# A change to a kernel

A Trainium2 kernel in Tile. Each change is traced through the code before it is run; then its result is given, and at the end why.

## The inputs

From the reference program:

~~~python
kernel_name = 'mk_decoder_preln_d1_seqx_r8_5a46d4'
~~~

The reference program's inputs, by name, type and shape:

~~~text
x: float32 [32, 128, 128]
ctx_1024: float32 [32, 128, 128]
L0_attn_W_attn: float32 [384, 128]
L0_attn_b_attn: float32 [384]
L0_attn_W_proj: float32 [128, 128]
L0_attn_b_proj: float32 [128]
L0_xattn_Wk: float32 [128, 128]
L0_xattn_Wv: float32 [128, 128]
L0_xattn_bv: float32 [128]
L0_xattn_Wq: float32 [128, 128]
L0_xattn_bq: float32 [128]
L0_xattn_Wo: float32 [128, 128]
L0_xattn_bo: float32 [128]
L0_ffn_router_w: float32 [8, 128]
L0_ffn_w_gate: float32 [8, 128, 256]
L0_ffn_w_up: float32 [8, 128, 256]
L0_ffn_w_down: float32 [8, 256, 128]
L0_ffn_sw_gate: float32 [128, 256]
L0_ffn_sw_up: float32 [128, 256]
L0_ffn_sw_down: float32 [256, 128]
L0_ffn_gate_w: float32 [1, 128]
~~~

## The kernel

This version passes the check below. Parts that the changes do not touch are left out, as marked.

~~~python
from contextlib import ExitStack
import concourse.bass as bass
import concourse.tile as tile
from concourse import mybir
from concourse.masks import make_identity
from concourse._compat import with_exitstack
FP = mybir.dt.float32
AF = mybir.ActivationFunctionType
ALU = mybir.AluOpType
AX = mybir.AxisListType
P = 128
NB = 4
NH = 16
HD = 8
NE = 8
FF = 256
EPS = 1e-5
TOP = 2
# ... lines 19 to 25 stand in the diff
LAY = 96
WID = 3 * LAY + P
S_BUFS = 3
# ... lines 29 to 34 stand in the diff
    def __init__(self):
        self.items = []
        self.writers, self.readers = {}, {}
        self.pools = {}
# ... lines 39 to 41 left out
    def tile(self, key, group, bufs, make):
        self.pools[key] = (group, bufs, make)
    def add(self, engine, cost, rank, fn, r=(), w=(), late=None, claims=()):
        n = len(self.items)
        after = set()
        for key in r:
            after.update(self.writers.get(key, ()))
        for key in w:
            after.update(self.readers.get(key, ()))
        for key in w:
            if key in r or self.readers.get(key):
                self.writers[key] = []
                self.readers[key] = []
            self.writers.setdefault(key, []).append(n)
        for key in r:
            if key not in w:
                self.readers.setdefault(key, []).append(n)
        late = self.LATE[engine] if late is None else late
        keys = tuple(sorted(set(r) | set(w) | set(claims), key=str))
        place, rank = rank if isinstance(rank, tuple) else (rank, rank)
        self.items.append((engine, cost, rank, fn, after, keys, late, place))
    def emit(self, look=0.25, ahead=12):
# ... lines 64 to 73 left out
        at = [0.0] * len(items)
# ... lines 75 to 78 left out
        taken = set()
# ... lines 80 to 82 left out
        while ready:
# ... lines 84 to 87 left out
            for n in ready:
                engine, cost, rank, fn, after, keys, late, place = items[n]
                t = max(at[n], free.get(engine, 0.0))
                ok = place <= until
                for key in keys:
                    if key in self.pools and key not in taken:
                        group, bufs, _ = self.pools[key]
# ... lines 95 to 112 left out
            engine, cost, rank, fn, after, keys, late, _ = items[n]
            for key in keys:
                if key in self.pools and key not in taken:
                    group, bufs, make = self.pools[key]
# ... lines 117 to 121 left out
            end = t + cost
# ... lines 123 to 175 left out
):
# ... lines 177 to 179 left out
    TC = NB * P
    PSUM = bass.MemoryType.PSUM
    const = ctx.enter_context(tc.tile_pool(name="const", bufs=1))
    keep = ctx.enter_context(tc.tile_pool(name="keep", bufs=1))
    xs = []
    for c in range(NCH):
        xs.append(keep.tile([P, NB, P], FP, tag=f"x{c}", name=f"x{c}"))
    gate_all = keep.tile([P, NCH, NB], FP, tag="gate", name="gate_all")
# ... lines 188 to 191 left out
    def load(shape, src, name, engine=None, dtype=FP):
        t = const.tile(shape, dtype, tag=name, name=name)
        (engine or nc.sync).dma_start(out=t, in_=src)
        return t
    plan = Plan()
    T = plan.t
    I32 = mybir.dt.int32
    U32 = mybir.dt.uint32
    def due(rank, name, shape, src, dtype=FP):
        t = const.tile(shape, dtype, tag=name, name=name)
        plan.own(name, t)
        plan.add("sp", 0.4, rank, lambda: nc.sync.dma_start(out=t, in_=src), w=[name])
        return t
    load_chunk(0)
    wqkv_sb = load([P, 3 * P], wqkvT, "wqkv", nc.scalar)
    b_col = load([P, 3], b_attn.rearrange("(s p) -> p s", p=P), "bcol", nc.scalar)
    rk_sb = load([P, P], rope_k, "ropek", nc.scalar)
    rq_sb = load([P, 4, 4, QB], rope_q, "ropeq", nc.scalar)
    causal_sb = load([P, QB], causal, "causal", nc.scalar)
    for c in range(NCH):
        plan.own(("x", c), xs[c])
        if c:
            plan.add("sp", 0.4, 8 * c - 14, lambda c=c: load_chunk(c), w=[("x", c)])
    perm_sb = due(-7, "perm", [P, P], perm)
    wproj_sb = due(-7, "wproj", [P, P], wprojT)
    bproj_sb = due(-7, "bproj", [P, P], b_proj.partition_broadcast(P))
    wk_sb = due(-6, "wk", [P, P], wk)
    wq_sb = due(-6, "wq", [P, P], wq)
    bq_col = due(-6, "bqcol", [P, 1], bq.rearrange("(p o) -> p o", o=1))
    wv_sb = due(-5, "wv", [P, P], wv)
    wo_sb = due(-5, "wo", [P, P], woT)
    bvx_col = due(-5, "bvxcol", [P, 1], bv.rearrange("(p o) -> p o", o=1))
    bo_sb = due(-5, "bo", [P, P], bo.partition_broadcast(P))
    rw_sb = due(-1, "rw", [P, NE + 1], rwT)
    rank_sb = due(-1, "rank", [P, NE], rank.partition_broadcast(P))
    tri_sb = due(-1, "tri", [P, P], tri)
    ids_sb = due(-1, "ids", [P, NB * NCH, TOP], ids, I32)
# ... lines 229 to 235 stand in the diff
    plan.own("ew", wgu_sb)
    def load_shared():
        nc.sync.dma_start(out=wgu_sb[:, NE, 0, :], in_=sw_gate)
        nc.sync.dma_start(out=wgu_sb[:, NE, 1, :], in_=sw_up)
# ... lines 240 to 242 left out
    plan.add("sp", 1.2, 4, load_shared, w=["sw"])
# ... lines 244 to 247 left out
            out=wd_sb[:, :NE], in_=w_down.rearrange("e (k p) d -> p e k d", p=P)
        )
    plan.add("sp", 1.2, 14, load_experts, w=["ew"])
    dram = ctx.enter_context(tc.tile_pool(name="dram", bufs=1, space=bass.MemoryType.DRAM))
# ... lines 252 to 266 stand in the diff
    warm = const.tile([P, 1], FP, tag="warm", name="warm")
    nc.vector.memset(warm, 0.0)
    nc.scalar.activation(warm, warm, AF.Exp)
    ident = const.tile([P, P], FP, tag="ident", name="ident")
    make_identity(nc, ident)
    mhalf = const.tile([P, NB], FP, tag="mhalf", name="mhalf")
    nc.gpsimd.memset(mhalf, -0.5)
    ones_sb = const.tile([P, P], FP, tag="ones", name="ones_sb")
    nc.gpsimd.memset(ones_sb, 1.0)
    causal_b = causal_sb.unsqueeze(1).unsqueeze(1).to_broadcast([P, 4, 2, QB])
    vbds, prs = [], []
    for n in range(2):
        t = keep.tile([P, NB, 4, 4, QB], FP, tag=f"vbd{n}", name=f"vbd{n}")
        vbds.append(t)
    for n in range(3):
        t = keep.tile([P, 2, WID], FP, tag=f"pr{n}", name=f"pr{n}")
        nc.vector.memset(t, 0.0)
        prs.append(t)
    rank_b = rank_sb.unsqueeze(1).to_broadcast([P, NB, NE])
    def rows(t):
        return t.unsqueeze(1).to_broadcast([P, NB, P])
    att = ExitStack()
    wp = att.enter_context(tc.tile_pool(name="wk", bufs=2))
    sm = att.enter_context(tc.tile_pool(name="sm", bufs=4))
    ps_s = att.enter_context(tc.tile_pool(name="ps_s", bufs=S_BUFS, space=PSUM))
    ps_m = att.enter_context(tc.tile_pool(name="ps_m", bufs=8 - 2 * S_BUFS, space=PSUM))
# ... lines 293 to 305 left out
    def tiles(pool, tag, bufs, shape, home=None):
        home = home or tag
        def of(*at):
            key = (tag, *at)
            name = "_".join(str(k) for k in key)
            plan.tile(
                key, home, bufs,
                lambda: pool.tile(shape, FP, tag=home, name=name, bufs=bufs),
            )
            return key
        return of
    k_st = tiles(sm, "st", 4, [P, NB, 6])
    k_mv = tiles(sm, "mv", 4, [P, NB, 2])
    k_rs = tiles(sm, "rs", 4, [P, NB])
    k_xn = tiles(wp, "xn", 3, [P, NB, P])
    for c in range(NCH):
        tiles(wp, "xn3", 4, [P, TC])(c)
    k_xnT = tiles(wp, "xnT", 3, [P, TC])
    k_pm = tiles(ps_m, "pm", 8 - 2 * S_BUFS, [P, TC])
    k_yr = tiles(wp, "yr", 2, [P, NB, P])
    k_s = tiles(ps_s, "s", S_BUFS, [P, 2, 4 * P])
# ... lines 327 to 333 stand in the diff
    k_pT = tiles(sm, "pT", 4, [P, 2, WID])
    k_rd = tiles(wp, "rd", 2, [P, NB * NH])
    k_rx = tiles(wp, "rx", 1, [P, NB * NH, HD])
    k_rt = tiles(wp, "rt", 1, [P, TC])
    k_rT = tiles(wp, "rT", 1, [P, TC], "rx")
    k_yT = tiles(wp, "yT", 1, [P, TC], "rt")
    k_cr = tiles(wp, "cr", 2, [P, NB, P])
    k_xq = tiles(wp, "xq", 1, [P, TC])
    k_xnm = tiles(sm, "xnm", 2, [P, NB])
    k_xpr = tiles(wp, "xpr", 1, [P, NB, P])
    k_xden = tiles(sm, "xden", 2, [P, NB])
    k_xrd = tiles(sm, "xrd", 2, [P, NB])
    k_xpT = tiles(wp, "xpT", 1, [P, TC])
    k_xcT = tiles(wp, "xcT", 1, [P, TC], "xq")
# ... lines 348 to 355 left out
    def folded(col, col_key, w_key, b_key, nm, rank):
        t, pm = held([P, P], f"bias_{nm}"), k_pm("fold", nm)
# ... lines 358 to 393 left out
    def layernorm(nm, c, rank, xn=None, at=None):
        st, mv, rs = k_st(nm, c), k_mv(nm, c), k_rs(nm, c)
        xn = xn or k_xn(nm, c)
        at = at or (lambda: T[xn])
        def stats():
            for i in range(NB):
                nc.vector.bn_stats(T[st][:, i, :], xs[c][:, i, :])
            for i in range(NB):
                nc.vector.bn_aggr(T[mv][:, i, :], T[st][:, i, :])
        def root():
# ... lines 404 to 424 stand in the diff
        at = at or (lambda: T[src])
# ... lines 426 to 433 stand in the diff
            "pe", 1.1, rank,
            lambda: nc.tensor.matmul(T[pm], lhsT, T[rhs], start=True, stop=True),
            r=[rhs, *also], w=[pm], claims=dst,
        )
        return pm
    def tokens(lhsT, rhs, nm, c, rank, *dst, also=()):
        pm = k_pm(nm, c)
        def go():
            for i in range(NB):
                t = slice(i * P, (i + 1) * P)
                nc.tensor.matmul(T[pm][:, t], T[lhsT][:, t], rhs, start=True, stop=True)
        plan.add("pe", 1.1, rank, go, r=[lhsT, *also], w=[pm], claims=dst)
        return pm
    def self_qkv(c, rank):
        xn = layernorm("a", c, rank)
        plan.add(
            "pool", 1.27, rank + 3,
            lambda: nc.gpsimd.tensor_tensor(xs[c], xs[c], rows(bp_sb), ALU.add),
            r=[("x", c), "bias_p"], w=[("x", c)],
        )
        xnT = k_xnT("a", c)
        transposed(xn, xnT, "ta", c, rank + 1)
# ... lines 456 to 462 stand in the diff
            r=[pq], w=[qT],
        )
        qes = []
        for b in range(NB):
            qe = k_qe(c, b)
            qes.append(qe)
            def widen(b=b, qe=qe):
                nc.gpsimd.tensor_tensor(
                    T[qe],
                    T[qT][:, b].rearrange("p (i q) -> p i q", i=4).unsqueeze(2)
                    .to_broadcast([P, 4, 4, QB]),
                    rq_sb,
# ... lines 475 to 502 stand in the diff
        vb = ("vbd", c % 2)
        for kb in range(4):
            for j in range(4):
                def place(kb=kb, j=j):
                    nc.gpsimd.tensor_copy(
                        T[vb][QB * j : QB * j + QB, :, kb, :, HD * j : HD * j + HD],
# ... lines 509 to 531 stand in the diff
            for i in range(4):
# ... lines 533 to 539 stand in the diff
                    e = slice(LAY * i, LAY * i + QB * (i + 1))
                    nc.scalar.activation(
# ... lines 542 to 550 stand in the diff
        if h == 0:
            return pT
        y = k_pm("y", c, b)
        pTs = (first, pT)
        def values():
            for kb in range(4):
                for g in range(4):
                    src = T[pTs[g // 2]][:, g % 2, P * kb : P * kb + QB]
                    if kb < 3:
                        src = bass.AP(
                            tensor=src.tensor, offset=src.offset,
                            ap=[src.ap[0], [LAY, 4 - kb], [1, QB]],
                        )
                    nc.tensor.matmul(
                        T[y][32 * g : 32 * g + 32, QB * kb : P],
                        T[vb][:, b, kb, g, :],
                        src,
                        start=(kb == 0),
# ... lines 569 to 575 stand in the diff
        )
    def self_out(c, qkv, rank):
# ... lines 578 to 584 stand in the diff
        plan.add(
            "pool", 0.6, rank,
            lambda: nc.gpsimd.tensor_copy(
                T[rx], T[rd].unsqueeze(2).to_broadcast([P, NB * NH, HD])
            ),
            r=[rd], w=[rx],
        )
        plan.add(
            "dve", 0.67, rank, lambda: nc.vector.transpose(T[rt], flat(T[rx])),
# ... lines 594 to 600 stand in the diff
            r=[yr, rT], w=[yT],
        )
        residual(yT, wproj_sb, "o", c, rank, "wproj")
    def residual(lhsT, w, nm, c, rank, key):
        po = tokens(lhsT, w, nm, c, rank, also=[key])
        plan.add(
            "dve", 0.68, rank,
            lambda: nc.vector.tensor_tensor(flat(xs[c]), T[po], flat(xs[c]), ALU.add),
            r=[po, ("x", c)], w=[("x", c)],
        )
    def context(c, rank):
        ct, cr = k_ct(c), k_cr(c)
        plan.add(
            "sp", 0.4, rank,
# ... lines 615 to 617 left out
        plan.add(
            "sp", 0.4, rank,
# ... lines 620 to 625 left out
    def cross(c, rank, xk, xv):
        xn = layernorm("x", c, rank)
        plan.add(
            "pool", 1.27, rank + 2,
            lambda: nc.gpsimd.tensor_tensor(xs[c], xs[c], rows(box_sb), ALU.add),
            r=[("x", c), "bias_o"], w=[("x", c)],
        )
        xnT = k_xnT("x", c)
        transposed(xn, xnT, "tx", c, rank + 1)
# ... lines 635 to 641 stand in the diff
            r=[pq, "bqk"], w=[xq],
        )
        s, nm, pr, den, rd = k_pm("xs", c), k_xnm(c), k_xpr(c), k_xden(c), k_xrd(c)
        def scores():
            for i in range(NB):
                t = slice(i * P, (i + 1) * P)
                nc.tensor.matmul(T[s][:, t], T[xq][:, t], T[xk][:, t], start=True, stop=True)
        plan.add("pe", 1.1, rank + 2, scores, r=[xq, xk], w=[s], claims=[nm, pr, den])
        plan.add(
            "dve", 0.68, rank + 2,
            lambda: nc.vector.tensor_reduce(T[nm], rows4(T[s]), AX.X, ALU.max, negate=True),
            r=[s], w=[nm],
        )
        def exponentials():
            for i in range(NB):
                nc.scalar.activation(
# ... lines 658 to 664 stand in the diff
        )
        xpT, xcT = k_xpT(c), k_xcT(c)
        plan.add(
            "pool", 1.04, rank + 2,
            lambda: nc.gpsimd.tensor_tensor(
                T[pr], T[pr], T[rd].unsqueeze(2).to_broadcast([P, NB, P]), ALU.mult
            ),
            r=[pr, rd], w=[pr],
        )
        transposed(pr, xpT, "tp", c, rank + 3)
        pc = k_pm("xc", c)
        def mix():
            for i in range(NB):
                t = slice(i * P, (i + 1) * P)
                nc.tensor.matmul(
# ... lines 680 to 686 stand in the diff
        tc.add_to_no_dep_group(group, inst.ins)
    def scatter(dst, index, src, group, bound):
        once(
            nc.gpsimd.indirect_dma_start(
                out=dst, out_offset=bass.IndirectOffsetOnAxis(ap=index, axis=0),
                in_=src, in_offset=None, bounds_check=bound, oob_is_err=False,
            ),
            group,
# ... lines 695 to 701 stand in the diff
        transposed(
            xr, ("xn3", c), "tf", c, rank + 1, at=lambda: T[xr][:, :, 0, 0:P]
        )
        pm = k_pm("pl", c)
        def small(nm, *shape, dtype=FP):
            key = (nm, c)
            plan.tile(
                key, nm, 2,
                lambda: sm.tile([P, *shape], dtype, tag=nm, name=f"{nm}_{c}", bufs=2),
            )
            return key
        mx, ex, sd, ri, pb = (
# ... lines 714 to 718 left out
        one, any_ = small("rone", TOP, NB, NE), small("rany", NB, NE)
        at, got = small("rat", NB, NE), small("rgot", TOP, NB, NE)
        place, index = small("rplace", TOP, NB), small("rindex", TOP, NB, dtype=U32)
        def wide(t):
            return t.unsqueeze(2).to_broadcast([P, NB, NE])
        def both(t):
            return t.unsqueeze(1).to_broadcast([P, TOP, NB, NE])
        def logits():
            for i in range(NB):
                nc.tensor.matmul(
# ... lines 729 to 735 stand in the diff
            nc.vector.tensor_reduce(T[mx], pl[:, :, 0:NE], AX.X, ALU.max)
            nc.vector.tensor_tensor(T[ex], pl[:, :, 0:NE], wide(T[mx]), ALU.subtract)
        plan.add("dve", 0.55, rank + 1, shifted, r=[pm], w=[mx, ex, ("gate", c)])
        plan.add(
            "act", 0.2, rank + 2,
            lambda: nc.scalar.activation(gate_all[:, c, :], gate_all[:, c, :], AF.Tanh, scale=0.5),
            r=[("gate", c)], w=[("gate", c)],
        )
        plan.add(
            "pool", 0.2, rank + 2.5,
            lambda: nc.gpsimd.tensor_scalar(
                gate_all[:, c, :], gate_all[:, c, :], 1.0, 0.25, ALU.add, ALU.mult
            ),
            r=[("gate", c)], w=[("gate", c)],
# ... lines 750 to 791 left out
        pr = k_pm("pr", c)
# ... lines 793 to 801 left out
        plan.add("pe", 0.5, rank + 2, ranks, r=[any_, acc, "tri"], w=[pr], claims=[at, got, place, index])
        def weights():
            nc.vector.scalar_tensor_tensor(T[got], T[one], 0.5, both(T[pb]), ALU.mult, ALU.mult)
            nc.vector.tensor_reduce(
                T[xr][:, :, :, P].rearrange("p b s -> p s b"), T[got], AX.X, ALU.add
            )
        plan.add("dve", 0.4, rank + 3, weights, r=[one, pb], w=[got, xr])
        def places():
            nc.vector.tensor_tensor(
                T[at], T[pr][:, 0 : NB * NE].rearrange("p (b e) -> p b e", b=NB),
                first_sb.unsqueeze(1).to_broadcast([P, NB, NE]), ALU.add,
            )
            nc.vector.tensor_tensor(T[got], T[one], both(T[at]), ALU.mult)
            nc.vector.tensor_reduce(T[place], T[got], AX.X, ALU.add)
# ... lines 816 to 822 stand in the diff
        plan.add(
            "pool", 0.25, rank + 2,
            lambda: nc.gpsimd.tensor_copy(
                T[xr][:, :, :, ROW - 1].bitcast(I32), ids_sb[:, NB * c : NB * c + NB, :]
            ),
            r=[xr, "ids"], w=[("xn", c, 2)],
        )
        for i in range(NB):
            for k in range(TOP):
                def send(i=i, k=k):
                    scatter(
                        rows_d[half], T[index][:, k, i : i + 1], T[xr][:, i, k, :],
                        f"rows{int(half)}", all_rows - 1,
# ... lines 836 to 841 left out
    def one_tile(nm, f, shape, dtype=FP, bufs=1):
        plan.tile(
            (nm, f), nm, bufs,
            lambda: sm.tile(shape, dtype, tag=nm, name=f"{nm}_{f}", bufs=bufs),
        )
        return (nm, f)
# ... lines 848 to 850 left out
    nc.vector.memset(base[:, NE : NE + 1], float(CAP * NE))
    nc.vector.memset(upto[:, 0:1], 0.0)
    def tiling(c, f, last, done, rank):
        n, end = STAGES[c], c + 1 == GROUPS[f][1]
        icnt = one_tile("icnt", c, [P, NE], I32)
        full = one_tile("full", c, [P, NE], I32)
        have, cum = one_tile("have", c, [P, NE]), one_tile("cum", c, [P, NE])
# ... lines 858 to 869 stand in the diff
            "pe", 0.2, rank + 2,
            lambda: nc.tensor.matmul(
                T[pn][:, 0:NE], ones_sb, T[last][:, NB, :], start=True, stop=True
            ),
            r=[last], w=[pn], claims=[icnt],
        )
        def amount():
            nc.vector.tensor_scalar(
                T[icnt], T[pn][:, 0:NE], float(P - 1) if end else 0.0, None, ALU.add
            )
        def table():
            wide = [P, n, NE]
            some = T[tcmp][:, 0:n]
            nc.vector.tensor_scalar(T[full], T[icnt], 7, None, ALU.logical_shift_right)
# ... lines 884 to 888 left out
            nc.vector.tensor_tensor(
                some, T[cum].unsqueeze(1).to_broadcast(wide),
                count_sb[:, 0, 0:n].unsqueeze(2).to_broadcast(wide), ALU.is_le,
            )
            nc.vector.tensor_reduce(T[te][:, 0:n], some, AX.X, ALU.add)
            nc.vector.tensor_scalar(T[ei][:, 0:n], T[te][:, 0:n], float(NE - 1), None, ALU.min)
            nc.vector.tensor_tensor(T[step], T[full], T[cum], ALU.subtract)
            nc.vector.scalar_tensor_tensor(
                base[:, 0:NE], T[step], float(P), first_sb, ALU.mult, ALU.add
            )
            nc.vector.tensor_tensor(T[step], base[:, 1:], base[:, 0:NE], ALU.subtract)
            nc.vector.tensor_tensor(
                some, some, T[step].unsqueeze(1).to_broadcast(wide), ALU.mult
            )
            nc.vector.tensor_reduce(T[tt][:, 0:n], some, AX.X, ALU.add)
            nc.vector.scalar_tensor_tensor(
# ... lines 905 to 910 stand in the diff
                if done:
                    nc.vector.tensor_tensor(T[taken], T[taken], T[done], ALU.add)
        more = ([done] if done else []) + ["count", "first"]
        keys = [full, have, cum, step, tcmp, te, tt, ei, oi, "base", "upto"]
        if not end:
            plan.add("dve", 0.18, rank + 2, amount, r=[pn], w=[icnt])
        else:
            npad, ipad = one_tile("npad", f, [P, 2, NE]), one_tile("ipad", f, [P, 2], I32)
            nown, iown = one_tile("nown", f, [P, 2]), one_tile("iown", f, [P, 1], I32)
            ncnt = one_tile("ncnt", f, [P, NE])
            def behind():
                amount()
                nc.vector.tensor_copy(T[ncnt], T[pn][:, 0:NE])
                nc.vector.tensor_tensor(
                    T[npad], T[ncnt].unsqueeze(1).to_broadcast([P, 2, NE]), mine_sb, ALU.mult
# ... lines 926 to 945 left out
            plan.add(
                "sp", 0.4, rank + 2,
                lambda: nc.sync.dma_start(
                    out=T[pad_sb].rearrange("p b k f -> p (b k) f"), in_=pad
# ... lines 950 to 952 left out
            def fill():
                scatter(
                    rows_d[f], T[ipad][:, 1:2].bitcast(U32), T[pad_sb][:, 0, 0, :],
                    f"rows{f}", all_rows - 1,
                )
                scatter(
                    rows_d[f].rearrange("(n s) f -> n (s f)", s=8),
                    T[ipad][:, 0:1].bitcast(U32),
                    T[pad_sb].rearrange("p b k f -> p (b k f)"), f"rows{f}", all_rows // 8 - 1,
                )
            plan.add(
# ... lines 964 to 970 stand in the diff
        g, u = gu
        nc.vector.scalar_tensor_tensor(out, th, 1.0, g, ALU.add, ALU.mult)
        nc.vector.tensor_tensor(out, out, u, ALU.mult)
    def shared(c, rank):
        hs = [k_h(c, 0), k_h(c, 1)]
        for k in range(2):
            s, h = k_s("h", c, k), hs[k]
            f = slice(k * P, (k + 1) * P)
            def into(s=s, f=f):
                for m in range(2):
                    nc.tensor.matmul(
                        T[s][:, m, :], wgu_sb[:, NE, m, f], T["xn3", c], start=True, stop=True
# ... lines 983 to 989 stand in the diff
            plan.add(
                "dve", 1.36, rank,
                lambda s=s, h=h: swish(T[h], (T[s][:, 0, :], T[s][:, 1, :]), T[h]),
                r=[s, h], w=[h],
            )
        po = k_pm("so", c)
        def out_of():
            for i in range(NB):
                for k in range(2):
                    nc.tensor.matmul(
                        T[po][:, i * P : (i + 1) * P], T[hs[k]][:, i * P : (i + 1) * P],
                        wd_sb[:, NE, k, :], start=(k == 0), stop=(k == 1),
                    )
        plan.add("pe", 1.8, rank + 0.5, out_of, r=[*hs, ("gate", c)], w=[po])
        def onto():
            for i in range(NB):
                nc.vector.scalar_tensor_tensor(
# ... lines 1007 to 1013 stand in the diff
    from_sp, from_pe = {}, {}
    def registers(engine, into, tab, c, n, most):
        _, got = nc.values_load_multi_w_load_instructions(
            T[tab][0:1, n : n + 4], engines=[engine], min_val=0, max_val=most,
            skip_runtime_bounds_check_because="the table's entries are bounded by how it is made",
        )
        for k in range(4):
            into[c, n + k] = got[k]
    def experts(c, f, i, tables, rank):
        ei, oi = tables
# ... lines 1024 to 1032 stand in the diff
            plan.add(
                "pe", 0.4, rank - 1,
                lambda: registers(mybir.EngineType.PE, from_pe, ei, c, i, NE - 1),
                r=[ei], w=[("pe", c, i)],
            )
# ... lines 1038 to 1044 stand in the diff
                r=[("rows", f), ("sp", c, q)], w=[xt],
            )
        px, s = k_pm("px", c, i), k_s("e", c, i)
# ... lines 1048 to 1056 stand in the diff
        def into():
            for k in range(2):
                nc.tensor.matmul(
                    T[s][:, k, :], T[xe][:, k, :],
                    wgu_sb[:, bass.ds(from_pe[c, i + k], 1), :, :]
# ... lines 1062 to 1068 stand in the diff
            r=[s], w=[h],
        )
        plan.add(
            "dve", 1.38, rank,
            lambda: swish(T[h], (T[s][:, :, 0:FF], T[s][:, :, FF:]), T[h]),
            r=[s, h], w=[h],
        )
        def turn():
            for k in range(2):
# ... lines 1078 to 1084 stand in the diff
        )
        def out_of():
            for k in range(2):
                for m in range(2):
                    nc.tensor.matmul(
                        T[s][:, k, FF : FF + P], T[h][:, k, m * P : (m + 1) * P],
                        wd_sb[:, bass.ds(from_pe[c, i + k], 1), m, :]
# ... lines 1092 to 1098 stand in the diff
                T[xt][:, :, 0:P], T[s][:, :, FF : FF + P],
                T[xt][:, :, P : P + 1].to_broadcast([P, 2, P]), ALU.mult,
            ),
            r=[s, xt], w=[xt],
        )
        for k in range(2):
            plan.add(
                "pool", 1.27, rank + 0.7,
                lambda k=k: scatter(
                    res_d[f], T[xt][:, k, ROW - 1 : ROW].bitcast(U32), T[xt][:, k, 0:P],
                    f"res{f}", NOWHERE - 1,
                ),
                r=[xt], w=[("res", f)], late=2.2,
            )
    def gather(c, rank):
        f, at = int(c >= GROUPS[1][0]), c * TC
# ... lines 1115 to 1121 stand in the diff
                    .rearrange("(t k b) d -> t k b d", k=TOP, b=NB)[:, k],
                ),
                r=[("res", f)], w=[z], late=3.0,
            )
            plan.add(
                "dve", 0.6, rank,
                lambda z=z: nc.vector.tensor_tensor(xs[c], xs[c], rows4(T[z]), ALU.add),
# ... lines 1129 to 1135 stand in the diff
            r=[("x", c)],
        )
    END = 2 * NB * NCH
    for c in range(NCH):
        n0 = c * NB * 2
        qkv = self_qkv(c, n0 - 8)
        xkv = context(c, n0 - 6)
        for b in range(NB):
            first = None
            for h in range(2):
                first = heads(c, b, h, qkv, n0 + 2 * b + h, first)
        self_out(c, qkv, n0 + 8)
# ... lines 1148 to 1162 left out
def _constants():
    import numpy as np
    T, d = P, HD
# ... lines 1166 to 1181 left out
    causal = np.where(
        np.arange(QB)[None, :] <= r[:, None] % QB, big.max, big.min
    ).astype(np.float32)
    rank = np.arange(NE, 0, -1).astype(np.float32)
    n = np.arange(P)
    tri = (n[:, None] < n[None, :]).astype(np.float32)
    c, b = np.arange(32) // NB, np.arange(32) % NB
    ids = (
        ((c * P + n[:, None]) * TOP * NB + b)[:, :, None] + NB * np.arange(TOP)
    ).astype(np.int32)
    pad = np.zeros((P, 8, ROW), np.float32)
    pad[:, :, ROW - 1] = (NOWHERE + n[:, None]).astype(np.int32).view(np.float32)
    each = np.stack([n // 16, n // 8], axis=1)
    mine = (each[:, :, None] == np.arange(NE)).astype(np.float32)
    part = np.stack(
        [n // 16 * CAP + n % 16 * 8 + 8, np.where(n < 64, n // 8 * CAP + n % 8, 1 << 20), n % 8],
# ... lines 1198 to 1204 stand in the diff
        "first": first, "count": count,
    }
def kernel(**inputs):
    import numpy as np
    import concourse.bacc as bacc
    from concourse.bass_utils import run_bass_kernel_spmd as run
    a = {k: np.asarray(v) for k, v in inputs.items()}
# ... lines 1212 to 1246 left out
    args.append(nc.dram_tensor("out_0_dram", a["x"].shape, FP, kind="ExternalOutput").ap())
# ... lines 1248 to 1251 left out
~~~

## The check

Each version is built for the chip and then run in the instruction-level simulator with its race detector on. The run must end, and the outputs must be finite and agree with the reference within bounds. A version can fail by a data race, a semaphore race, a deadlock, NaN or inf, wrong values, a read of memory that it has not written, or a refusal by the build. The simulator fills memory that was never written with NaN and refuses most reads of bytes that still belong to an earlier tile. Tile gives a tile its slot at its first write; tiles of one tag take their slots in the order in which the code first writes them, while other ready work may be reordered; a deadlock over slots is found when the kernel is built.

## Change 1, to the kernel above

~~~diff
--- before.py
+++ after.py
@@ -19,7 +19,7 @@
 CAP = 30 * 128
 GROUPS = ((0, 7), (7, 8))
 STAGES = {1: 8, 2: 8, 3: 8, 4: 8, 5: 8, 6: 24, 7: 16}
-SPARE = 24
+MOST = 24
 ROW = 130
 NOWHERE = 8192
 QB = 32
@@ -29,6 +29,7 @@
 SHARED = tuple(8 * c + 28 for c in range(8))
 EXPERTS = {c: (8 * c + 21, 1.0) for c in range(1, 6)}
 EXPERTS[6], EXPERTS[7] = (68, 0.5), (80, 0.5)
+DENSE = 3
 URGE = 1
 class Plan:
     LATE = {"pe": 0.3, "dve": 0.15, "act": 0.25, "pool": 0.2, "sp": 2.0}
@@ -229,7 +230,7 @@
     first_sb = due(-1, "first", [P, NE], first.partition_broadcast(P))
     part_sb = due(15, "part", [P, 3], part)
     mine_sb = due(15, "mine", [P, 2, NE], mine)
-    count_sb = due(5, "count", [P, 2, SPARE], count.partition_broadcast(P))
+    count_sb = due(5, "count", [P, 2, MOST], count.partition_broadcast(P))
     wgu_sb = const.tile([P, NE + 1, 2, FF], FP, tag="wgu", name="wgu_sb")
     wd_sb = const.tile([P, NE + 1, 2, P], FP, tag="wd", name="wd_sb")
     plan.own("sw", wgu_sb)
@@ -252,15 +253,14 @@
     rows_d, res_d = [], []
     for f in range(len(GROUPS)):
         rows_d.append(
-            dram.tile([NE * CAP + SPARE * P, ROW], FP, tag=f"rows{f}", name=f"rows_d{f}")
+            dram.tile([NE * CAP + P, ROW], FP, tag=f"rows{f}", name=f"rows_d{f}")
         )
         res_d.append(dram.tile([NOWHERE, P], FP, tag=f"res{f}", name=f"res_d{f}"))
         plan.own(("rows", f), rows_d[f])
         plan.add(
             "sp", 0.4, 6,
             lambda f=f: nc.sync.dma_start(
-                out=rows_d[f][NE * CAP :, :].rearrange("(s p) f -> p s f", p=P),
-                in_=pad[:, 0:1, :].to_broadcast([P, SPARE, ROW]),
+                out=rows_d[f][NE * CAP :, :], in_=pad[:, 0, :],
             ),
             w=[("spare", f)],
         )
@@ -327,7 +327,7 @@
     k_qT = tiles(wp, "qT", 1, [P, NB, P])
     k_qe = tiles(wp, "qe", 6, [P, 4, 4, QB])
     k_ct = tiles(wp, "ct", 2, [P, TC])
-    k_kT = tiles(wp, "kT", 1, [P, NB, P])
+    k_kT = tiles(wp, "kT", 2, [P, NB, P])
     k_v = tiles(wp, "v", 1, [P, NB, 4, 4, HD])
     k_den = tiles(wp, "den", 2, [P, NB, 4, 4])
     k_nm = tiles(sm, "nm", 3, [P, 2, 4])
@@ -404,21 +404,14 @@
             nc.gpsimd.tensor_scalar(T[rs], T[mv][:, :, 1], EPS, None, ALU.add)
             nc.gpsimd.tensor_tensor(T[rs], T[rs], mhalf, ALU.pow)
         def scaled():
-            nc.gpsimd.tensor_tensor(
-                at(), at(), T[rs].unsqueeze(2).to_broadcast([P, NB, P]), ALU.mult
-            )
-        plan.add("dve", 1.5, rank, stats, r=[("x", c)], w=[st, mv])
-        plan.add(
-            "pool", 1.25, rank + 0.3, root, r=[mv], w=[rs],
-        )
-        plan.add(
-            "pool", 1.04, rank + 0.3,
-            lambda: nc.gpsimd.tensor_tensor(
-                at(), xs[c], T[mv][:, :, 0:1].to_broadcast([P, NB, P]), ALU.subtract
-            ),
-            r=[mv, ("x", c)], w=[xn],
-        )
-        plan.add("pool", 1.04, rank + 0.3, scaled, r=[rs, xn], w=[xn])
+            for i in range(NB):
+                nc.gpsimd.tensor_scalar(
+                    at()[:, i, :], xs[c][:, i, :], T[mv][:, i, 0:1], T[rs][:, i : i + 1],
+                    ALU.subtract, ALU.mult,
+                )
+        plan.add("dve", 1.2, rank, stats, r=[("x", c)], w=[st, mv])
+        plan.add("pool", 1.25, rank + 0.3, root, r=[mv], w=[rs])
+        plan.add("pool", 1.2, rank + 0.3, scaled, r=[rs, mv, ("x", c)], w=[xn])
         return xn
     def transposed(src, dst, nm, c, rank, at=None):
         pm = k_pm(nm, c)
@@ -426,8 +419,8 @@
         def turn():
             for i in range(NB):
                 nc.tensor.transpose(T[pm][:, i * P : (i + 1) * P], at()[:, i, :], ident)
-        plan.add("pe", 0.7, rank, turn, r=[src], w=[pm], claims=[dst])
-        plan.add("act", 0.5, rank, lambda: nc.scalar.copy(T[dst], T[pm]), r=[pm], w=[dst])
+        plan.add("pe", 0.6, rank, turn, r=[src], w=[pm], claims=[dst])
+        plan.add("act", 0.62, rank, lambda: nc.scalar.copy(T[dst], T[pm]), r=[pm], w=[dst])
     def product(lhsT, rhs, nm, c, rank, *dst, also=()):
         pm = k_pm(nm, c)
         plan.add(
@@ -456,7 +449,7 @@
         qT = k_qT(c)
         pq = product(wqkv_sb[:, 0:P], xnT, "q", c, rank + 2, qT)
         plan.add(
-            "act", 0.5, rank + 2,
+            "act", 0.72, rank + 2,
             lambda: nc.scalar.activation(
                 flat(T[qT]), T[pq], AF.Identity, bias=b_col[:, 0:1], scale=1.0
             ),
@@ -475,28 +468,36 @@
                     ALU.mult,
                 )
             plan.add("pool", 1.26, rank + 3 + b, widen, r=[qT], w=[qe])
-        kT = k_kT(c)
-        pk = product(wqkv_sb[:, P : 2 * P], xnT, "k", c, rank + 2.2, kT)
-        plan.add(
-            "dve", 0.68, rank + 2.2,
-            lambda: nc.vector.scalar_tensor_tensor(
-                T[kT], T[pk].rearrange("p (b t) -> p b t", b=NB), b_col[:, 1:2],
-                rows(rk_sb), ALU.add, ALU.mult,
-            ),
-            r=[pk], w=[kT],
-        )
-        kz = ("kz", c % 2)
+        kT = k_kT(c) if c else None
+        kz = ("kz", c % 2) if c < DENSE else None
+        pk = product(wqkv_sb[:, P : 2 * P], xnT, "k", c, rank + 2.2, *([kT] if kT else []))
+        def turned(out, t):
+            nc.vector.scalar_tensor_tensor(
+                out, T[pk][t].rearrange("p (b t) -> p b t", b=NB), b_col[t, 1:2],
+                rk_sb[t].unsqueeze(1).to_broadcast([t.stop - t.start, NB, P]),
+                ALU.add, ALU.mult,
+            )
+        groups = [slice(QB * g, QB * g + QB) for g in range(4)]
         def spread():
-            for g in range(4):
-                t = slice(QB * g, QB * g + QB)
-                nc.sync.dma_start(
-                    out=T[kz][t, g, :], in_=T[kT][t].rearrange("p b t -> p (b t)")
-                )
-        plan.add("sp", 0.4, rank + 2.2, spread, r=[kT], w=[kz], late=2.4)
+            for g, t in enumerate(groups):
+                if c:
+                    nc.sync.dma_start(
+                        out=T[kz][t, g, :], in_=T[kT][t].rearrange("p b t -> p (b t)")
+                    )
+                else:
+                    turned(T[kz][t, g, :].rearrange("p (b t) -> p b t", b=NB), t)
+        if c:
+            plan.add(
+                "dve", 0.8, rank + 2.2, lambda: turned(T[kT], slice(0, P)), r=[pk], w=[kT]
+            )
+            if kz:
+                plan.add("sp", 2.0, rank + 2.2, spread, r=[kT], w=[kz], late=2.4)
+        else:
+            plan.add("dve", 3.0, rank + 2.2, spread, r=[pk], w=[kz])
         v = k_v(c)
         pv = tokens(xnT, wqkv_sb[:, 2 * P : 3 * P], "v", c, rank + 2.4, v)
         plan.add(
-            "act", 0.5, rank + 2.4,
+            "act", 0.62, rank + 2.4,
             lambda: nc.scalar.copy(T[v].rearrange("p b g j d -> p (b g j d)"), T[pv]),
             r=[pv], w=[v],
         )
@@ -509,23 +510,35 @@
                         T[v][QB * kb : QB * kb + QB, :, :, j, :],
                     )
                 plan.add("pool", 0.3, rank + 4, place, r=[v], w=[vb])
-        return qes, kz, vb, k_den(c), k_yr(c)
+        return qes, (kz, kT), vb, k_den(c), k_yr(c)
     def keys(s, i):
         bank, at = ((0, 160), (1, 128), (1, 32), (0, 0))[i]
         return T[s][:, bank].rearrange("p (g k) -> p g k", g=2)[:, :, at : at + QB * (i + 1)]
     def heads(c, b, h, qkv, n, first):
-        qes, kz, vb, den, yr = qkv
+        qes, (kz, kT), vb, den, yr = qkv
         s, nm, pr, pT = k_s(n), k_nm(n), ("pr", n % 3), k_pT(n)
         qe = qes[b]
         def scores():
-            for i in range(4):
+            if kz:
+                for i in range(4):
+                    nc.tensor.matmul(
+                        keys(s, i), T[qe][:, i].rearrange("p j q -> p (j q)"),
+                        T[kz][:, 2 * h : 2 * h + 2, b * P : b * P + QB * (i + 1)],
+                        start=True, stop=True,
+                    )
+                return
+            for i, gg in ((3, 0), (2, 1), (3, 1), (2, 0), (0, 0), (1, 1), (0, 1), (1, 0)):
+                lo = QB * (2 * h + gg)
                 nc.tensor.matmul(
-                    keys(s, i),
-                    T[qe][:, i].rearrange("p j q -> p (j q)"),
-                    T[kz][:, 2 * h : 2 * h + 2, b * P : b * P + QB * (i + 1)],
-                    start=True, stop=True,
-                )
-        plan.add("pe", 1.1, n - URGE, scores, r=[qe, kz], w=[s], claims=[nm, den])
+                    keys(s, i)[:, gg, :],
+                    T[qe][lo : lo + QB, i].rearrange("p j q -> p (j q)"),
+                    T[kT][lo : lo + QB, b, 0 : QB * (i + 1)],
+                    start=True, stop=True, tile_position=(lo, 0),
+                )
+        plan.add(
+            "pe", 1.35 if kz else 0.95, n - URGE, scores, r=[qe, kz or kT], w=[s],
+            claims=[nm, den],
+        )
         def maxima():
             diag = T[s].rearrange("p u (g i k) -> p (u g) i k", g=2, i=4)[:, :, 1:3, QB:]
             nc.vector.tensor_tensor(diag, diag, causal_b, ALU.min)
@@ -533,7 +546,7 @@
                 nc.vector.tensor_reduce(
                     T[nm][:, :, i], keys(s, i), AX.X, ALU.max, negate=True
                 )
-        plan.add("dve", 1.7, n - URGE, maxima, r=[s], w=[s, nm])
+        plan.add("dve", 1.45, n - URGE, maxima, r=[s], w=[s, nm])
         def exponentials():
             for i in range(4):
                 for gg in range(2):
@@ -542,9 +555,9 @@
                         T[pr][:, gg, e], keys(s, i)[:, gg, :], AF.Exp, bias=T[nm][:, gg, i : i + 1],
                         accum_out=T[den][:, b, i, 2 * h + gg : 2 * h + gg + 1],
                     )
-        plan.add("act", 2.5, n - URGE, exponentials, r=[s, nm], w=[pr, den])
-        plan.add(
-            "dve", 1.0, n + 0.5 - URGE,
+        plan.add("act", 2.6, n - URGE, exponentials, r=[s, nm], w=[pr, den])
+        plan.add(
+            "dve", 1.05, n + 0.5 - URGE,
             lambda: nc.vector.transpose(flat(T[pT]), flat(T[pr])),
             r=[pr], w=[pT],
         )
@@ -569,7 +582,7 @@
                         stop=(kb == 3),
                         tile_position=(0, 32 * g),
                     )
-        plan.add("pe", 1.3, n + 0.6 - URGE, values, r=[*pTs, vb], w=[y], claims=[yr])
+        plan.add("pe", 0.9, n + 0.6 - URGE, values, r=[*pTs, vb], w=[y], claims=[yr])
         plan.add(
             "act", 0.3, n + 0.6 - URGE, lambda: nc.scalar.copy(T[yr][:, b, :], T[y][:, 0:P]),
             r=[y], w=[yr],
@@ -578,7 +591,7 @@
         _, _, _, den, yr = qkv
         rd, rx, rt, rT, yT = k_rd(c), k_rx(c), k_rt(c), k_rT(c), k_yT(c)
         plan.add(
-            "dve", 0.67, rank,
+            "dve", 0.55, rank,
             lambda: nc.vector.reciprocal(T[rd], T[den].rearrange("p b i g -> p (b i g)")),
             r=[den], w=[rd],
         )
@@ -594,7 +607,7 @@
             r=[rx], w=[rt],
         )
         pr = product(perm_sb, rt, "rd", c, rank, rT, also=["perm"])
-        plan.add("act", 0.5, rank, lambda: nc.scalar.copy(T[rT], T[pr]), r=[pr], w=[rT])
+        plan.add("act", 0.62, rank, lambda: nc.scalar.copy(T[rT], T[pr]), r=[pr], w=[rT])
         plan.add(
             "pool", 1.27, rank,
             lambda: nc.gpsimd.tensor_tensor(T[yT], flat(T[yr]), T[rT], ALU.mult),
@@ -635,7 +648,7 @@
         xq = k_xq(c)
         pq = product(wqk_sb, xnT, "xq", c, rank + 1, xq, also=["wqk"])
         plan.add(
-            "act", 0.5, rank + 1,
+            "act", 0.73, rank + 1,
             lambda: nc.scalar.activation(
                 T[xq], T[pq], AF.Identity, bias=bqk_col, scale=1.0
             ),
@@ -658,7 +671,7 @@
                     T[pr][:, i, :], T[s][:, i * P : (i + 1) * P], AF.Exp,
                     bias=T[nm][:, i : i + 1], accum_out=T[den][:, i : i + 1],
                 )
-        plan.add("act", 1.4, rank + 2, exponentials, r=[s, nm], w=[pr, den])
+        plan.add("act", 1.55, rank + 2, exponentials, r=[s, nm], w=[pr, den])
         plan.add(
             "dve", 0.16, rank + 2, lambda: nc.vector.reciprocal(T[rd], T[den]),
             r=[den], w=[rd],
@@ -680,7 +693,7 @@
                     T[pc][:, t], T[xv][:, i, :], T[xpT][:, t], start=True, stop=True
                 )
         plan.add("pe", 1.1, rank + 3, mix, r=[xv, xpT], w=[pc], claims=[xcT])
-        plan.add("act", 0.5, rank + 3, lambda: nc.scalar.copy(T[xcT], T[pc]), r=[pc], w=[xcT])
+        plan.add("act", 0.62, rank + 3, lambda: nc.scalar.copy(T[xcT], T[pc]), r=[pc], w=[xcT])
         residual(xcT, wvo_sb, "xo", c, rank + 3, "wvo")
     def once(inst, group):
         tc.declare_no_dep(inst.ins, group=group, reason="distinct rows")
@@ -695,7 +708,7 @@
         )
     k_xr = tiles(wp, "xr", 2, [P, NB, TOP, ROW])
     k_acc = tiles(sm, "acc", 2, [P, NB + 1, NE])
-    all_rows = NE * CAP + SPARE * P
+    all_rows = NE * CAP + P
     def route(c, rank):
         xr = k_xr(c)
         layernorm("f", c, rank, xn=xr, at=lambda: T[xr][:, :, 0, 0:P])
@@ -729,7 +742,7 @@
                     T[pm][:, i * (NE + 1) : (i + 1) * (NE + 1)],
                     T["xn3", c][:, i * P : (i + 1) * P], rw_sb, start=True, stop=True,
                 )
-        plan.add("pe", 1.2, rank + 1, logits, r=[("xn3", c), "rw"], w=[pm], claims=[mx, ex])
+        plan.add("pe", 0.95, rank + 1, logits, r=[("xn3", c), "rw"], w=[pm], claims=[mx, ex])
         def shifted():
             pl = T[pm][:, 0 : NB * (NE + 1)].rearrange("p (b e) -> p b e", b=NB)
             nc.vector.tensor_copy(gate_all[:, c, :], pl[:, :, NE])
@@ -816,7 +829,7 @@
             nc.vector.tensor_copy(T[index], T[place])
         plan.add("dve", 0.75, rank + 3, places, r=[pr, one, got, "first"], w=[at, got, place, index])
         plan.add(
-            "act", 0.5, rank + 2,
+            "act", 0.75, rank + 2,
             lambda: nc.scalar.copy(T[xr][:, :, 1, 0:P], T[xr][:, :, 0, 0:P]),
             r=[("xn", c), xr], w=[("xn", c, 1)],
         )
@@ -858,12 +871,12 @@
         step = one_tile("step", c, [P, NE])
         plan.tile(
             ("tcmp", c), "tcmp", 1,
-            lambda: sm.tile([P, SPARE, NE], FP, tag="tcmp", name=f"tcmp_{c}", bufs=1),
+            lambda: sm.tile([P, MOST, NE], FP, tag="tcmp", name=f"tcmp_{c}", bufs=1),
         )
         tcmp = ("tcmp", c)
-        te, tt = one_tile("te", c, [P, SPARE]), one_tile("tt", c, [P, SPARE])
-        ei = one_tile("ei", c, [P, SPARE], I32, 2)
-        oi = one_tile("oi", c, [P, SPARE], I32, 2)
+        te, tt = one_tile("te", c, [P, MOST]), one_tile("tt", c, [P, MOST])
+        ei = one_tile("ei", c, [P, MOST], I32, 2)
+        oi = one_tile("oi", c, [P, MOST], I32, 2)
         taken = None if end else one_tile("done", c, [P, NE], FP, 2)
         pn = k_pm("n", c)
         plan.add(
@@ -905,6 +918,10 @@
                 T[oi][:, 0:n], count_sb[:, 1, 0:n], base[:, 0:1], T[tt][:, 0:n],
                 ALU.add, ALU.add,
             )
+            if end:
+                nc.vector.tensor_scalar(
+                    T[oi][:, 0:n], T[oi][:, 0:n], float(NE * CAP), None, ALU.min
+                )
             if taken:
                 nc.vector.tensor_scalar(upto[:, 1:], T[cum], float(n), None, ALU.min)
                 nc.vector.tensor_tensor(T[taken], upto[:, 1:], upto[:, 0:NE], ALU.subtract)
@@ -964,7 +981,7 @@
                 "pool", 2.54, rank + 5, fill, r=[ipad, pad_sb, ("spare", f)],
                 w=[("rows", f)], late=2.2,
             )
-        plan.add("dve", 3.0, rank + 4, table, r=[icnt, *more], w=keys + ([taken] if taken else []))
+        plan.add("dve", 2.7, rank + 4, table, r=[icnt, *more], w=keys + ([taken] if taken else []))
         return (ei, oi), taken
     k_h = tiles(wp, "h", 2, [P, TC])
     def swish(th, gu, out):
@@ -983,7 +1000,7 @@
                     )
             plan.add("pe", 1.75, rank, into, r=[("xn3", c), "sw"], w=[s], claims=[h])
             plan.add(
-                "act", 0.5, rank,
+                "act", 0.62, rank,
                 lambda s=s, h=h: nc.scalar.activation(T[h], T[s][:, 0, :], AF.Tanh, scale=0.5),
                 r=[s], w=[h],
             )
@@ -1007,7 +1024,7 @@
                     xs[c][:, i, :], T[po][:, i * P : (i + 1) * P],
                     gate_all[:, c, i : i + 1], xs[c][:, i, :], ALU.mult, ALU.add,
                 )
-        plan.add("dve", 1.35, rank + 0.5, onto, r=[po, ("gate", c), ("x", c)], w=[("x", c)])
+        plan.add("dve", 1.15, rank + 0.5, onto, r=[po, ("gate", c), ("x", c)], w=[("x", c)])
     k_xt = tiles(sm, "xt", 6, [P, 2, ROW])
     k_xe = tiles(sm, "xe", 3, [P, 2, P])
     k_he = tiles(sm, "he", 3, [P, 2, FF])
@@ -1024,9 +1041,9 @@
         q = i - i % 4
         if i == q:
             plan.add(
-                "sp", 0.5, rank - 4,
+                "sp", 1.3, rank - 4,
                 lambda: registers(
-                    mybir.EngineType.SP, from_sp, oi, c, i, NE * CAP + (SPARE - 1) * P
+                    mybir.EngineType.SP, from_sp, oi, c, i, NE * CAP
                 ),
                 r=[oi], w=[("sp", c, i)],
             )
@@ -1038,7 +1055,7 @@
         xt, xe, h = k_xt(c, i), k_xe(c, i), k_he(c, i)
         for k in range(2):
             plan.add(
-                "sp", 0.15, rank - 4,
+                "sp", 0.55, rank - 4,
                 lambda k=k: nc.sync.dma_start(
                     out=T[xt][:, k, :], in_=rows_d[f][bass.ds(from_sp[c, i + k], P), :]
                 ),
@@ -1048,9 +1065,9 @@
         def over():
             for k in range(2):
                 nc.tensor.transpose(T[px][:, k * P : (k + 1) * P], T[xt][:, k, 0:P], ident)
-        plan.add("pe", 0.25, rank - 0.5, over, r=[xt], w=[px], claims=[xe])
-        plan.add(
-            "act", 0.37, rank - 0.5,
+        plan.add("pe", 0.35, rank - 0.5, over, r=[xt], w=[px], claims=[xe])
+        plan.add(
+            "act", 0.4, rank - 0.5,
             lambda: nc.scalar.copy(T[xe].rearrange("p k t -> p (k t)"), T[px][:, 0 : 2 * P]),
             r=[px], w=[xe],
         )
@@ -1062,7 +1079,7 @@
                     .rearrange("p e m f -> p (e m f)"),
                     start=True, stop=True,
                 )
-        plan.add("pe", 1.72, rank, into, r=[xe, ("pe", c, q), "ew"], w=[s], claims=[h])
+        plan.add("pe", 1.85, rank, into, r=[xe, ("pe", c, q), "ew"], w=[s], claims=[h])
         plan.add(
             "act", 0.6, rank,
             lambda: nc.scalar.activation(T[h], T[s][:, :, 0:FF], AF.Tanh, scale=0.5),
@@ -1078,7 +1095,7 @@
                 for m in range(2):
                     t = slice(m * P, (m + 1) * P)
                     nc.tensor.transpose(T[s][:, k, t], T[h][:, k, t], ident)
-        plan.add("pe", 0.45, rank + 0.5, turn, r=[h], w=[s])
+        plan.add("pe", 0.55, rank + 0.5, turn, r=[h], w=[s])
         plan.add(
             "act", 0.6, rank + 0.5, lambda: nc.scalar.copy(T[h], T[s][:, :, 0:FF]),
             r=[s, h], w=[h],
@@ -1092,7 +1109,7 @@
                         .rearrange("p e d -> p (e d)"),
                         start=(m == 0), stop=(m == 1),
                     )
-        plan.add("pe", 0.86, rank + 0.7, out_of, r=[h, ("pe", c, q)], w=[s])
+        plan.add("pe", 1.0, rank + 0.7, out_of, r=[h, ("pe", c, q)], w=[s])
         plan.add(
             "dve", 0.43, rank + 0.7,
             lambda: nc.vector.tensor_tensor(
@@ -1115,7 +1132,7 @@
         for k in range(TOP):
             z = (k_xn, k_xnT)[k]("z", c)
             plan.add(
-                "sp", 0.15, rank,
+                "sp", 0.45, rank,
                 lambda z=z, k=k: nc.sync.dma_start(
                     out=rows4(T[z]),
                     in_=res_d[f][TOP * at : TOP * (at + TC), :]
@@ -1129,7 +1146,7 @@
                 r=[z, ("x", c)], w=[("x", c)],
             )
         plan.add(
-            "sp", 0.15, rank + 0.5,
+            "sp", 0.5, rank + 0.5,
             lambda: nc.sync.dma_start(
                 out=out[c * NB : (c + 1) * NB].rearrange("b t d -> t b d"), in_=xs[c]
             ),
@@ -1198,7 +1215,7 @@
         axis=1,
     ).astype(np.float32)
     first = (CAP * np.arange(NE)).astype(np.float32)
-    count = np.stack([np.arange(SPARE), P * np.arange(SPARE)]).astype(np.float32)
+    count = np.stack([np.arange(MOST), P * np.arange(MOST)]).astype(np.float32)
     return {
         "rope_q": rope_q, "rope_k": fT, "perm": perm, "causal": causal, "rank": rank,
         "part": part, "tri": tri, "ids": ids, "pad": pad, "mine": mine,
~~~

### Trace

1. Hunks in order.
- `SPARE` becomes `MOST` (24); new `DENSE = 3`.
- `rows_d` shrinks to `NE * CAP + P` = 30848 rows; the spare fill is one block from `pad[:, 0, :]`; `all_rows` follows.
- `k_kT` goes from 1 to 2 slots.
- `layernorm`: subtract and scale merge into four GpSimd `tensor_scalar` calls with two pointer scalars.
- `self_qkv`: chunk 0 writes `kz` from `pk` on VectorE by quadrant; chunks 1 and 2 keep the DMA spread; chunks 3 to 7 have no `kz`.
- `scores`: a new branch of eight row-tiled matmuls into the PSUM tile `s`, `tile_position=(lo, 0)`.
- `table`: `oi` is clamped to `NE * CAP` when `end`; the SP register bound drops to `NE * CAP`.
- All other hunks alter plan costs, so only emission order.

2. Layernorm. Does `scaled` read anything unwritten? `T[mv][:, i, 0:1]` is written by `bn_aggr` in `stats`, and `T[rs][:, i : i + 1]` by `root`. Both are fp32 `[P, 1]` in SBUF, so no PSUM operand reaches GpSimd. The result is (x − mean)·rs, as before. `r=[rs, mv, ("x", c)]` keeps the later `w=[("x", c)]` bias add behind this read. The removed subtract took with it only an edge on `xn`, which `w=[xn]` now carries. For routing, `at()[:, i, :]` is `xr[:, i, 0, 0:P]`, a plain 128-wide run.

3. Chunk 0 spread. `groups` gives partitions 0–31, 32–63, 64–95, 96–127. For g = 1: out `kz[32:64, 1, :]`, in0 `pk[32:64]` in PSUM, scalar `b_col[32:64, 1:2]`, in1 `rk_sb[32:64]`. One tensor input is in PSUM, and all operands start on the same partition, so the SBUF inputs share a quadrant. The bytes written are the diagonal blocks that the DMA spread wrote. The off-diagonal blocks of `kz` are written in lines left out. `kT` is `None` for c = 0, and `heads` takes the `if kz:` branch, so it is not read. For c = 1, 2 `kz` is `("kz", 1)`, `("kz", 0)`, filled as before; `w=[kz]` follows the readers of chunk 0.

4. Values of the new `scores` branch (c ≥ 3). The old product contracted all 128 partitions of `qe[:, i]` against `kz[:, 2h+gg]`, whose data lie on partitions of group 2h+gg. The new one contracts `qe[lo:lo+32, i]` with `kT[lo:lo+32, b, 0:32(i+1)]`, the same terms. `lo` is 0 and 32 for h = 0, and 64 and 96 for h = 1. It matches both operands' start partition, and the output starts at partition 0, agreeing with column 0. `kT` is now read until the last head of chunk c, and `bufs=2` lets chunk c+1 write the other slot; `r=[qe, kz or kT]` records the read.

5. Banks. `s` is `[P, 2, 512]` fp32: two banks of 2 KiB, with `g` splitting each into 256 columns. `keys` gives:
- i = 0: bank 0, columns 160–191
- i = 1: bank 1, columns 128–191
- i = 2: bank 1, columns 32–127
- i = 3: bank 0, columns 0–127

with gg adding 256. For h = 0 the issue order is:
- (3,0): bank 0, row tile 0
- (2,1): bank 1, row tile 32
- (3,1): bank 0, row tile 32
- (2,0): bank 1, row tile 0
- (0,0): bank 0, row tile 0
- (1,1): bank 1, row tile 32
- (0,1): bank 0, row tile 32
- (1,0): bank 1, row tile 0

All outputs span 128 partitions, so all four quadrants of each bank. Columns are disjoint and every matmul has `start=True, stop=True`, so cleared written-bits harm no sum.

6. Can two row tiles write one bank at once? The Trainium skill, page "PSUM — Partial Sum Buffer", states that different row tiles may not access one bank at the same time, that software must synchronise them, and that the collision was measured as an error. Direct neighbours of different row tiles alternate banks, which covers pairs 1–2, 3–4, 5–6, 7–8. Matmuls 1 and 3 are both bank 0, on row tiles 0 and 32, with only matmul 2 between. The same holds for 2 and 4, 3 and 5, and onward.

7. What orders 1 before 3? The Trainium skill, page "TensorE: Matmul & The Clock Gate", states that matmuls start and end in program order but that those on different row groups run concurrently, starting about 4 ns apart. So order of ends does not separate 3's start from 1's end. Matmul 1 streams 128 columns; matmul 2, concurrent on the other row tile, streams 96, and matmul 3 queues behind 2 on that tile. Nothing makes 3 wait for 1 to finish draining into bank 0. Both halves gg belong to one tile `T[s]`, and within one tile two TensorE writes get queue order only from Tile. No line in `scores` adds a wait or gives each row tile its own PSUM tile. The suspicion stays open: an unordered pair of writes from different row tiles into one bank, in every `scores` call from n = 24 (c = 3, b = 0, h = 0) to n = 63.

8. Spare rows. `oi` is `count[1] + base[0] + tt`, which resolves to `base[e] + 128·slot`. For a slot past all tiles, e = 8 and `base[NE]` = 30720, so `oi` = 30720 + 128·slot, up to 30720 + 23·128 before. A read of 128 rows must now start at or below 30720. The clamp runs only for `end`, that is c = 6 and c = 7. For c = 1 to 5, n = 8: after chunk c, 1024(c+1) rows are routed, at most 8·127 = 1016 stay in partial tiles, and `taken` removes at most 8 tiles per stage. At c = 1 that leaves at least (2048 − 1016)/128 > 8 tiles; at c = 5, (6144 − 1016)/128 > 40 less 32 taken leaves at least 8. All eight slots are real, so `oi` stays below 30720. Which chunk's count each stage sees is set in lines left out. Clamped slots all read the one spare block, whose id column is `NOWHERE + p`, beyond `NOWHERE - 1`, so the scatter drops them. Values below 2^24 pass the fp32 `min` exactly. 30848/8 = 3856 keeps the `s=8` view whole.

9. Space and slots. The second `kT` slot adds 2 KiB per partition; the total cannot be formed from the printed lines. The slot accounting in `emit` under the new costs is left out.

10. Weighing. Steps 2 to 4 and 8 close. The fault of step 7 stands on printed lines and recurs in 40 calls, first at chunk 3. A space refusal or slot deadlock at build would come earlier but nothing printed shows one. The forecast is a PSUM bank conflict between row tiles in `scores`, unless the check treats one intervening matmul as enough separation.

Verdict before the run: it fails with a data race (chance of passing: 36 in 100).

### Result

The version failed with a data race.

~~~text
PsumBankConflict: PSUM bank conflict (core 0): PE WRITE(s_24_1305) and the earlier PE WRITE(s_24_1305) both use PSUM bank 0, partitions 0-31, and nothing orders them: the earlier instruction is PE instruction #326 and engine PE is only synchronized with PE instructions through #317. PSUM collision: two Tensor Engine matmuls from different row tiles (stationary operands at SBUF partitions 0 and 32, tiling mode 32x128) write the same PSUM bank quadrant (partitions 0-127 and 0-127) without ordering. The PE array runs different row tiles of one tiling mode concurrently; on trn2 this is NRT error 1004 (PSUM_COLLISION) at 4 or more fp32 columns per matmul and silently wrong sums at 1-2 columns.
Prior Instruction I-1306 :  PE Matmult wait:S[Pool_49]>=120 out=[dt.float32@s_24_1305_set:[[1024, 128], [1, 128]]] in=[dt.float32@kT_3_1270_set:[[512, 32], [1, 128]], dt.float32@qe_3_0_1281_set+384:[[512, 32], [1, 128]]] start_tensor_calc=True stop_tensor_calc=True tile_size=(32, 128) tile_position=(0, 0) 
Current Instruction I-1308 :  PE Matmult out=[dt.float32@s_24_1305_set+256:[[1024, 128], [1, 128]]] in=[dt.float32@kT_3_1270_set+16384:[[512, 32], [1, 128]], dt.float32@qe_3_0_1281_set+16768:[[512, 32], [1, 128]]] start_tensor_calc=True stop_tensor_calc=True tile_size=(32, 128) tile_position=(32, 0) 
~~~

## Trying a fix

Step 7 found it: I-1306 (PE #326, row tile 0) and I-1308 (row tile 32, element 256) are matmuls (3,0) and (3,1) into bank 0 of `s_24_1305`, with PE ordered only through #317. Each row tile needs its own bank wherever `kz` is `None`.

~~~diff
--- before.py
+++ after.py
@@ -512,7 +512,11 @@
                 plan.add("pool", 0.3, rank + 4, place, r=[v], w=[vb])
         return qes, (kz, kT), vb, k_den(c), k_yr(c)
-    def keys(s, i):
-        bank, at = ((0, 160), (1, 128), (1, 32), (0, 0))[i]
-        return T[s][:, bank].rearrange("p (g k) -> p g k", g=2)[:, :, at : at + QB * (i + 1)]
+    def keys(s, i, kz):
+        part, at = ((0, 160), (1, 128), (1, 32), (0, 0))[i]
+        if kz:
+            both = T[s][:, part].rearrange("p (g k) -> p g k", g=2)
+        else:
+            both = T[s].rearrange("p g (u k) -> p g u k", u=2)[:, :, part, :]
+        return both[:, :, at : at + QB * (i + 1)]
     def heads(c, b, h, qkv, n, first):
         qes, (kz, kT), vb, den, yr = qkv
@@ -523,5 +527,5 @@
                 for i in range(4):
                     nc.tensor.matmul(
-                        keys(s, i), T[qe][:, i].rearrange("p j q -> p (j q)"),
+                        keys(s, i, kz), T[qe][:, i].rearrange("p j q -> p (j q)"),
                         T[kz][:, 2 * h : 2 * h + 2, b * P : b * P + QB * (i + 1)],
                         start=True, stop=True,
@@ -531,5 +535,5 @@
                 lo = QB * (2 * h + gg)
                 nc.tensor.matmul(
-                    keys(s, i)[:, gg, :],
+                    keys(s, i, kz)[:, gg, :],
                     T[qe][lo : lo + QB, i].rearrange("p j q -> p (j q)"),
                     T[kT][lo : lo + QB, b, 0 : QB * (i + 1)],
@@ -545,5 +549,5 @@
             for i in range(4):
                 nc.vector.tensor_reduce(
-                    T[nm][:, :, i], keys(s, i), AX.X, ALU.max, negate=True
+                    T[nm][:, :, i], keys(s, i, kz), AX.X, ALU.max, negate=True
                 )
         plan.add("dve", 1.45, n - URGE, maxima, r=[s], w=[s, nm])
@@ -553,5 +557,5 @@
                     e = slice(LAY * i, LAY * i + QB * (i + 1))
                     nc.scalar.activation(
-                        T[pr][:, gg, e], keys(s, i)[:, gg, :], AF.Exp, bias=T[nm][:, gg, i : i + 1],
+                        T[pr][:, gg, e], keys(s, i, kz)[:, gg, :], AF.Exp, bias=T[nm][:, gg, i : i + 1],
                         accum_out=T[den][:, b, i, 2 * h + gg : 2 * h + gg + 1],
                     )
~~~

With `kz` `None`, `gg` now picks the bank and the old bank number picks the 256-column half, so each bank sees one row tile. All four quarters keep their diagonal columns, 96–127 and 160–191, so `causal_b` still fits. No space is added. `maxima` now reduces across two banks, as the mask already does. The main risk is a later fault hidden so far: the clamp, the spare rows or emission order under the new costs. Chance of passing: 77 in 100.

The patched version passed the check.

The run confirms the patched version in the simulator; it was not run on a chip. The patch cures the fault: with `kz` `None`, `gg` picks the bank, so the two row tiles of a call never share one. It adds no wait and keeps the row tiling, the issue order and the rest of change 1. Chunks below `DENSE` keep the old layout. No printed line shows another place to mend.

## Why change 1 failed

The rule is that two matmuls on different row tiles of one tiling mode may not write one PSUM bank quadrant at the same time, and that queue order on TensorE does not keep them apart. It comes from the Trainium skill, page "PSUM — Partial Sum Buffer", which measured error 1004 at 4 or more fp32 columns per matmul, so a chip would be expected to raise that error (not run).

Before change 1 the same `keys` layout was protected by full 128-partition contractions with no row tiles.

The trace in hindsight. The forecast was right, and steps 5 to 7 decided it. The result settles the doubt in step 10: one intervening matmul is not ordering. It also shows that the build did not refuse the version over space or slots (step 9). Step 3 rested on left-out lines for the off-diagonal blocks of `kz`, and step 8 on left-out lines for each stage's count. The patch touches neither place, and the patched version passed.

To carry over. When matmuls are split into row tiles with `tile_position=(lo, 0)`, list the PSUM bank each row tile writes across the whole sequence, not only for neighbours. Row tiles of one tiling mode that write the same quadrant of a bank need a bank each, or a real wait or an explicit drain between them; interleaving the issue order gives none of these.
